# A change to a kernel

A Trainium2 kernel in Tile for eight cores. Each change is traced through the code before it is run; then its result is given, and at the end why.

## The inputs

From the reference program:

~~~python
kernel_name = 'mk_seq_postln_d1_jaxref_r8_eb6085'
_drawn_inputs = setup_float32
def setup_float32(seed: int=0):
    np.random.seed(seed)
    _w = jnp.asarray
    def _L0_attn_setup():
        import jax, jax.numpy as jnp
        import numpy as np
        MAX_DIST = 8
        GUIDANCE_WEIGHT = 0.4
        EPS_MAG = 1e-06
        EPS_COS = 1e-08
        EPS_WSUM = 1e-08
        key = jax.random.key(0)
        k1, k2 = jax.random.split(key)
        embeddings = jax.random.normal(k1, (4, 256, 128), dtype=jnp.float32)
        guidance_trajectories = jax.random.normal(k2, (64, 128), dtype=jnp.float32)
        return {'embeddings': embeddings, 'guidance_trajectories': guidance_trajectories}
    _L0_attn_in = _L0_attn_setup()
    def _L0_ffn_setup():
        import jax, jax.numpy as jnp
        import numpy as np
        B, S, D, F, E = (4, 256, 128, 512, 8)
        LN_EPS = 1e-05
        key = jax.random.key(0)
        ks = jax.random.split(key, 6)
        sc = 0.02
        return {'x': jax.random.normal(ks[0], (B, S, D), dtype=jnp.float32), 'Wr': jax.random.normal(ks[1], (D, E), dtype=jnp.float32) * sc, 'br': jnp.zeros((E,), jnp.float32), 'ln_g': jnp.ones((D,), jnp.float32), 'ln_b': jnp.zeros((D,), jnp.float32), 'W1': jax.random.normal(ks[2], (E, D, F), dtype=jnp.float32) * sc, 'b1': jnp.zeros((E, F), jnp.float32), 'W2': jax.random.normal(ks[3], (E, F, D), dtype=jnp.float32) * sc, 'b2': jnp.zeros((E, D), jnp.float32)}
    _L0_ffn_in = _L0_ffn_setup()
    _d = {'L0_attn_embeddings': _L0_attn_in['embeddings'], 'L0_attn_guidance_trajectories': _L0_attn_in['guidance_trajectories'], 'L0_ffn_Wr': _L0_ffn_in['Wr'], 'L0_ffn_br': _L0_ffn_in['br'], 'L0_ffn_ln_g': _L0_ffn_in['ln_g'], 'L0_ffn_ln_b': _L0_ffn_in['ln_b'], 'L0_ffn_W1': _L0_ffn_in['W1'], 'L0_ffn_b1': _L0_ffn_in['b1'], 'L0_ffn_W2': _L0_ffn_in['W2'], 'L0_ffn_b2': _L0_ffn_in['b2']}
    _x0 = _d['L0_attn_embeddings']
    _d['L0_attn_embeddings'] = jax.random.normal(jax.random.fold_in(jax.random.key(0), 1), (16, 256, 128), dtype=_x0.dtype)
    del _x0
    return _d
def setup_float32(seed=0):
    import zlib
    import numpy as np
    out = dict(_drawn_inputs(seed))
    spreads = {'L0_ffn_br': (0.0, 0.376),
     'L0_ffn_ln_g': (1.0, 0.6),
     'L0_ffn_ln_b': (0.0, 0.8),
     'L0_ffn_b1': (0.0, 0.8),
     'L0_ffn_b2': (0.0, 0.463)}
    factors = {'L0_ffn_Wr': 2.717, 'L0_ffn_W1': 4.831, 'L0_ffn_W2': 3.854}
    for name, (base, spread) in spreads.items():
        noise = np.random.default_rng([zlib.crc32(name.encode()), seed]).standard_normal(out[name].shape)
        drawn = base * np.exp(spread * noise) if base else spread * noise
        out[name] = jnp.asarray(drawn.astype(out[name].dtype))
    for name, factor in factors.items():
        out[name] = (out[name] * factor).astype(out[name].dtype)
    return out
def setup_inputs():
    return {k: jnp.asarray(v).astype(jnp.bfloat16) for k, v in setup_float32(0).items()}
~~~

## The kernel

This version passes the check below.

~~~python
import numpy as np
import ml_dtypes
from concourse import mybir
import concourse.bass as bass
from concourse.libnrt import logical_to_physical_core_id, PhysicalAddress, get_dma_mask_from_physical
F32 = mybir.dt.float32
BF = mybir.dt.bfloat16
U32 = mybir.dt.uint32
ACT = mybir.ActivationFunctionType
ALU = mybir.AluOpType
AX = mybir.AxisListType
def input_shard_spec():
    return {"L0_attn_embeddings": (("core_a", "core_b", "hbm"), None, None)}
def _consts():
    bf = ml_dtypes.bfloat16
    at = np.zeros((256, 256), np.float32)
    rs = np.ones(256, np.float32)
    for s in range(1, 256):
        w = min(s, 8)
        rs[s] = 10.0 * (w - 1) if w > 1 else 10.0
        for k in range(w):
            at[s - w + k, s] = (w - 1) + 9 * k if w > 1 else 1.0
    a = at.reshape(128, 2, 128, 2).transpose(0, 1, 3, 2).reshape(128, 512).astype(bf)
    cf = (1e-8 * rs.reshape(128, 2)).astype(np.float32)
    cf = np.concatenate([cf, np.arange(128, dtype=np.float32)[:, None], np.zeros((128, 1), np.float32)], 1)
    return a, cf
MASK_ON_EVAC = (0, 1, 2)
ORDER = (0, 3, 4, 1, 5, 2, 6, 7)
UNITS = ((0, 0), (3, 0), (0, 1), (3, 1), (4, 0), (1, 0), (4, 1), (1, 1), (5, 0), (5, 1), (2, 0), (6, 0), (2, 1), (6, 1), (7, 0), (7, 1))
AHEAD = 3
def kernel(tc, ins, outs):
    nc = tc.nc
    x, g = ins["L0_attn_embeddings"], ins["L0_attn_guidance_trajectories"]
    out = outs[0]
    V, S, T, P = nc.vector, nc.scalar, nc.tensor, nc.gpsimd
    at_np, cf_np = _consts()
    at_d = nc.inline_tensor(at_np, name="at")
    cf_d = nc.inline_tensor(cf_np, name="cf")
    E = mybir.EngineType
    with (
        tc.sbuf_pool(name="k", bufs=1) as k,
        tc.sbuf_pool(name="w", bufs=2) as w,
        tc.sbuf_pool(name="hsp", bufs=6) as hsp,
        tc.sbuf_pool(name="xmp", bufs=8) as xmp,
        tc.psum_pool(name="pa", bufs=7) as pa,
        tc.psum_pool(name="py", bufs=1) as py,
    ):
        gsb = k.tile([64, 128], BF, name="gsb")
        nc.sync.dma_start(out=gsb[:], in_=g[:, :])
        xt = k.tile([128, 2, 2, 128], BF, name="xt")
        nc.sync.dma_start(out=xt[:], in_=x.rearrange("b (p j) d -> p b j d", j=2))
        warm = k.tile([128, 2], F32, name="warm")
        V.memset(warm[:], 0.0)
        S.activation(warm[:, 1:2], warm[:, 0:1], ACT.Exp)
        wr = k.tile([128, 8], BF, name="wr")
        nc.sync.dma_start(out=wr[:], in_=ins["L0_ffn_Wr"][:, :])
        atb = k.tile([128, 512], BF, name="atb")
        nc.sync.dma_start(out=atb[:], in_=at_d[:])
        lg = k.tile([128, 2], BF, name="lg")
        nc.sync.dma_start(out=lg[:, 0:1], in_=ins["L0_ffn_ln_g"].rearrange("(p o) -> p o", o=1))
        nc.sync.dma_start(out=lg[:, 1:2], in_=ins["L0_ffn_ln_b"].rearrange("(p o) -> p o", o=1))
        w1 = k.tile([128, 8, 512], BF, name="w1")
        w2 = k.tile([128, 8, 4, 128], BF, name="w2")
        b1 = k.tile([1, 8, 512], BF, name="b1")
        for q in range(2):
            nc.sync.dma_start(out=w1[:, 4 * q:4 * q + 4, :], in_=ins["L0_ffn_W1"][4 * q:4 * q + 4].rearrange("e d f -> d e f"))
            if q == 0:
                nc.sync.dma_start(out=b1[:], in_=ins["L0_ffn_b1"].rearrange("(o e) f -> o e f", o=1))
        cf = k.tile([128, 4], F32, name="cf_sb")
        nc.sync.dma_start(out=cf[:], in_=cf_d[:])
        brb = k.tile([128, 8], BF, name="brb")
        nc.sync.dma_start(out=brb[:], in_=ins["L0_ffn_br"].rearrange("(o e) -> o e", o=1).broadcast_to([128, 8]))
        b2 = k.tile([8, 128], BF, name="b2")
        nc.sync.dma_start(out=b2[:], in_=ins["L0_ffn_b2"][:, :])
        for q in range(2):
            nc.sync.dma_start(out=w2[:, 4 * q:4 * q + 4], in_=ins["L0_ffn_W2"][4 * q:4 * q + 4].rearrange("e (p c) d -> p e c d", c=4))
        at = atb[:].rearrange("p (a j q) -> p a j q", a=2, j=2)
        epsr, iotap = cf[:, 0:2], cf[:, 2:3]
        ones = k.tile([128, 128], BF, name="ones")
        ident_t = k.tile([128, 128], BF, name="ident")
        shift_t = k.tile([128, 128], BF, name="shift")
        nident_t = k.tile([128, 128], BF, name="nident")
        ident, shift, nident = ident_t[:], shift_t[:], nident_t[:]
        mh = k.tile([128, 8], F32, name="mh")
        xTs = k.tile([128, 2, 2, 132], BF, name="xTs")
        xn = k.tile([128, 2, 2, 128], BF, name="xn")
        every = k.tile([128, 2, 8, 256], BF, name="every")
        junk = k.tile([128, 1024], F32, name="junk")
        gss = k.tile([64, 2], F32, name="gss")
        gn = k.tile([64, 128], BF, name="gn")
        gw = k.tile([128, 2, 72], BF, name="gw")
        gT = k.tile([128, 64], BF, name="gT")
        g4 = k.tile([64, 137], BF, name="g4")
        cw = k.tile([128, 8], F32, name="cw")
        xws = k.tile([128, 2, 2, 8], F32, name="xws")
        brf = k.tile([128, 8], F32, name="brf")
        mm = k.tile([128, 128], BF, name="mm")
        lgf = k.tile([128, 2], F32, name="lgf")
        wp = k.tile([128, 8, 512], BF, name="wp")
        yb = py.tile([128, 4, 128], F32, name="yb")
        D = [dict() for _ in range(2)]
        def warmup(n):
            wm = pa.tile([128, 512], F32, name="wm", tag="A")
            for _ in range(n):
                T.matmul(wm[:, 0:128], lhsT=ones[:], rhs=ones[:], start=True, stop=True, skip_group_check=True)
        def setup():
            V.memset(ones[:], 1.0)
            P.affine_select(ident, ones[:], pattern=[[-1, 128]], compare_op=ALU.is_equal, fill=0.0, base=0, channel_multiplier=1)
            V.tensor_scalar(nident, ident, -1.0, None, ALU.mult)
            P.affine_select(shift, ones[:], pattern=[[-1, 128]], compare_op=ALU.is_equal, fill=0.0, base=-1, channel_multiplier=1)
            P.memset(mh[:], -0.5)
            V.memset(xTs[:, :, 0, 128:132], 0.0)
            V.memset(xn[:, :, :, 0], 1.0)
            V.memset(g4[:, 128:129], 0.0)
        def gss_():
            V.scalar_tensor_tensor(junk[0:64, 0:128], gsb[:], 1.0, gsb[:], ALU.mult, ALU.mult, accum_out=gss[:, 0:1])
            V.tensor_scalar(gss[:, 0:1], gss[:, 0:1], 1e-16, None, ALU.max)
            P.tensor_tensor(gss[:, 1:2], gss[:, 0:1], mh[0:64, 0:1], ALU.pow)
        def front(h):
            d = D[h]
            d["pd"] = pd = pa.tile([128, 512], F32, name="pd", tag="A")
            d["dif"] = dif = pd[:, 0:256].rearrange("p (j d) -> p j d", j=2)
            T.matmul(dif, lhsT=nident, rhs=xt[:, h], start=True, stop=False, skip_group_check=True)
            for j in range(2):
                T.matmul(dif[:, j], lhsT=(shift if j else ident), rhs=xt[:, h, 1 - j, :], start=False, stop=True, skip_group_check=True)
            pt = pa.tile([128, 1024], BF, name="pt", tag="A")
            for j in range(2):
                T.transpose(pt[:, 128 * j:128 * j + 128], xt[:, h, j, :], ident)
            d["ss"] = ss = w.tile([128, 2], F32, name="ss")
            S.activation(junk[:, 256 * h:256 * h + 128], dif[:, 0], ACT.Square, accum_out=ss[:, 0:1])
            S.activation(junk[:, 256 * h + 128:256 * h + 256], dif[:, 1], ACT.Square, accum_out=ss[:, 1:2])
            V.tensor_copy(xTs[:, h, :, 0:128], pt[:, 0:256].rearrange("p (j q) -> p j q", j=2))
            sc = w.tile([128, 2], F32, name="sc")
            V.tensor_scalar(sc[:], ss[:], 1e-19, None, ALU.max)
            d["iv"] = iv = w.tile([128, 2], F32, name="iv")
            P.tensor_tensor(iv[:], sc[:], mh[:, 0:2], ALU.pow)
        def gprep():
            V.tensor_scalar(gn[:], gsb[:], gss[:, 1:2], 2.0, ALU.mult, ALU.mult)
            ptg = pa.tile([128, 1024], BF, name="ptg", tag="A")
            T.transpose(ptg[:, 0:64], gn[:], ident[0:64, 0:64])
            T.transpose(ptg[:, 64:128], gsb[:], ident[0:64, 0:64])
            V.tensor_copy(gw[:, 0, 0:64], ptg[:, 0:64])
            S.mul(gw[:, 1, 0:64], ptg[:, 0:64], -1.0)
            S.copy(gT[:], ptg[:, 64:128])
            V.tensor_copy(gw[:, 0, 64:72], wr[:])
            V.tensor_scalar(gw[:, 1, 64:72], wr[:], -1.0, None, ALU.mult)
        def gprep3():
            psg = pa.tile([128, 512], F32, name="psg", tag="A")
            T.matmul(psg[0:64, 0:8], lhsT=gT[:], rhs=wr[:], start=True, stop=True, skip_group_check=True)
            T.matmul(psg[:, 16:24], lhsT=ones[:], rhs=wr[:], start=True, stop=True, skip_group_check=True)
            for b in range(2):
                for j in range(2):
                    T.matmul(psg[:, 32 + 16 * b + 8 * j:40 + 16 * b + 8 * j], lhsT=xTs[:, b, j, 0:128], rhs=wr[:], start=True, stop=True, skip_group_check=True)
            V.tensor_scalar(g4[:, 0:128], gsb[:], 0.4, None, ALU.mult)
            V.tensor_scalar(g4[:, 129:137], psg[0:64, 0:8], 0.4, None, ALU.mult)
            V.tensor_scalar(cw[:], psg[:, 16:24], -1.0, None, ALU.mult)
            S.copy(xws[:].rearrange("p b j e -> p (b j e)"), psg[:, 32:64])
        def mprep():
            P.tensor_copy(lgf[:], lg[:])
            P.tensor_scalar(mm[:], ident, lgf[:, 0:1], None, ALU.mult)
            P.tensor_scalar(mm[0:1, :], ones[0:1, :], lgf[0:1, 0:1], -1.0, ALU.mult, ALU.mult)
            P.tensor_copy(mm[:, 0:1], lg[:, 1:2])
            P.tensor_copy(brf[:], brb[:])
        def wprep(i):
            e = ORDER[i]
            pw = pa.tile([128, 512], F32, name="pw", tag="A")
            T.matmul(pw[:], lhsT=mm[:], rhs=w1[:, e, :], start=True, stop=False)
            T.matmul(pw[:], lhsT=ident[0:1, :], rhs=b1[:, e, :], start=False, stop=True)
            if i % 2:
                S.copy(wp[:, e, :], pw[:])
            else:
                V.tensor_copy(wp[:, e, :], pw[:])
        def attn(h):
            d = D[h]
            dif, pd, ss, iv = d["dif"], d["pd"], d["ss"], d["iv"]
            dots = pd[:, 256:400].rearrange("p (j c) -> p j c", j=2)
            for j in range(2):
                hi = xTs[:, h, 1, 0:128] if j == 0 else xTs[:, h, 0, 1:129]
                T.matmul(dots[:, j], lhsT=hi, rhs=gw[:, 0, :], start=True, stop=False, skip_group_check=True)
                T.matmul(dots[:, j], lhsT=xTs[:, h, j, 0:128], rhs=gw[:, 1, :], start=False, stop=True, skip_group_check=True)
            inv = w.tile([128, 2], F32, name="inv")
            V.scalar_tensor_tensor(inv[:], ss[:], 1e-12, iv[:], ALU.is_gt, ALU.mult)
            mag = w.tile([128, 2], F32, name="mag")
            V.tensor_tensor(mag[:], ss[:], iv[:], ALU.mult)
            nm = w.tile([128, 2], F32, name="nm")
            V.tensor_reduce(nm[:], dots[:, :, 0:64], AX.X, ALU.max, negate=True)
            bi = w.tile([128, 2], F32, name="bi")
            V.tensor_tensor(bi[:], nm[:], inv[:], ALU.mult)
            c = w.tile([128, 2], F32, name="c")
            S.activation(c[:], mag[:], ACT.Tanh, scale=2.0)
            ex = w.tile([128, 2, 64], F32, name="ex")
            den = w.tile([128, 2], F32, name="den")
            for j in range(2):
                S.activation(ex[:, j], dots[:, j, 0:64], ACT.Exp, bias=bi[:, j:j + 1], scale=inv[:, j:j + 1], accum_out=den[:, j:j + 1])
            cs = w.tile([128, 2], F32, name="cs")
            V.scalar_tensor_tensor(cs[:], c[:], 0.6, inv[:], ALU.mult, ALU.mult)
            cn = w.tile([128, 2, 137], BF, name="cn")
            V.tensor_scalar(cn[:, 0, 0:128], dif[:, 0], cs[:, 0:1], None, ALU.mult)
            S.activation(cn[:, 1, 0:128], dif[:, 1], ACT.Copy, scale=cs[:, 1:2])
            P.tensor_copy(cn[:, :, 128], c[:])
            V.tensor_tensor(cn[:, :, 129:137], dots[:, :, 64:72], cs[:].rearrange("p (j o) -> p j o", o=1).broadcast_to([128, 2, 8]), ALU.mult)
            rd = w.tile([128, 2], F32, name="rd")
            V.reciprocal(rd[:], den[:])
            Q = w.tile([128, 2, 64], BF, name="Q")
            for j in range(2):
                V.tensor_scalar(Q[:, j], ex[:, j], rd[:, j:j + 1], c[:, j:j + 1], ALU.mult, ALU.mult)
            yield
            pn = pa.tile([128, 512], F32, name="pn", tag="A")
            num = pn[:, 0:274].rearrange("p (j c) -> p j c", j=2)
            paq = pa.tile([128, 512], F32, name="paq", tag="A")
            first = True
            for j in range(2):
                for a in range(2):
                    T.matmul(num[:, j], lhsT=at[:, a, j], rhs=cn[:, a], start=first, stop=False, skip_group_check=True)
                    first = False
            for a in range(2):
                T.matmul(paq[0:64, 0:256], lhsT=Q[:, a], rhs=at[:, a].rearrange("p j q -> p (j q)"), start=(a == 0), stop=(a == 1))
            aq = w.tile([64, 2, 128], BF, name="aq")
            S.copy(aq[:], paq[0:64, 0:256].rearrange("p (j q) -> p j q", j=2))
            yield
            for j in range(2):
                T.matmul(num[:, j], lhsT=aq[:, j], rhs=g4[:], start=False, stop=True, skip_group_check=True)
            rw = w.tile([128, 2], F32, name="rw")
            V.tensor_tensor(rw[:], num[:, :, 128], epsr, ALU.max)
            V.reciprocal(rw[:], rw[:])
            z = w.tile([128, 2, 128], F32, name="z")
            zw = w.tile([128, 2, 8], F32, name="zw")
            st = w.tile([128, 2, 6], F32, name="st")
            mv = w.tile([128, 2, 2], F32, name="mv")
            for j in range(2):
                V.scalar_tensor_tensor(z[:, j], num[:, j, 0:128], rw[:, j:j + 1], xt[:, h, j, :], ALU.mult, ALU.add)
            for j in range(2):
                V.bn_stats(st[:, j], z[:, j])
            for j in range(2):
                V.bn_aggr(mv[:, j], st[:, j])
            vv = w.tile([128, 2, 2], F32, name="vv")
            V.tensor_scalar(vv[:, 0], mv[:, :, 1], 1e-5, None, ALU.add)
            V.tensor_scalar(vv[:, 1], mv[:, :, 1], 1.0 + 1e-5, 1e-10, ALU.mult, ALU.add)
            rr = w.tile([128, 2, 2], F32, name="rr")
            P.tensor_tensor(rr[:, 0], vv[:, 0], mh[:, 0:2], ALU.pow)
            P.tensor_tensor(rr[:, 1], vv[:, 1], mh[:, 0:2], ALU.pow)
            d["x1"] = x1 = w.tile([128, 2, 128], F32, name="x1")
            for j in range(2):
                P.tensor_scalar(x1[:, j], z[:, j], mv[:, j, 0:1], rr[:, 0, j:j + 1], ALU.subtract, ALU.mult)
            for j in range(2):
                V.scalar_tensor_tensor(zw[:, j], num[:, j, 129:137], rw[:, j:j + 1], xws[:, h, j], ALU.mult, ALU.add)
            for j in range(2):
                V.scalar_tensor_tensor(zw[:, j], cw[:], mv[:, j, 0:1], zw[:, j], ALU.mult, ALU.add)
            lo = w.tile([128, 2, 8], F32, name="lo")
            for j in range(2):
                V.scalar_tensor_tensor(lo[:, j], zw[:, j], rr[:, 0, j:j + 1], brf[:], ALU.mult, ALU.add)
            m8 = w.tile([128, 2, 8], F32, name="m8")
            x8 = w.tile([128, 2, 8], U32, name="x8")
            for j in range(2):
                V.max(m8[:, j], lo[:, j])
            for j in range(2):
                V.max_index(x8[:, j], m8[:, j], lo[:, j])
            xi = w.tile([128, 2], BF, name="xi")
            V.tensor_copy(xi[:], x8[:, :, 0])
            nb = w.tile([128, 1], F32, name="nb")
            V.scalar_tensor_tensor(nb[:], mv[:, 0, 0:1], -1.0, rr[:, 1, 0:1], ALU.mult, ALU.mult)
            S.activation(xn[:, h, 0, 1:128], z[:, 0, 1:128], ACT.Identity, scale=rr[:, 1, 0:1], bias=nb[:])
            V.tensor_scalar(xn[:, h, 1, 1:128], z[:, 1, 1:128], mv[:, 1, 0:1], rr[:, 1, 1:2], ALU.subtract, ALU.mult)
            yield
            pmi = pa.tile([128, 512], F32, name="pmi", tag="A")
            for j in range(2):
                T.matmul(pmi[:, 128 * j:128 * j + 128], lhsT=xi[:, j:j + 1].broadcast_to([128, 128]), rhs=ident, start=True, stop=True, skip_group_check=True)
            pxn = pa.tile([128, 1024], BF, name="pxn", tag="A")
            for j in range(2):
                T.transpose(pxn[:, 128 * j:128 * j + 128], xn[:, h, j], ident)
            d["xnT"] = xnT = w.tile([128, 256], BF, name="xnT")
            S.copy(xnT[:], pxn[:, 0:256])
            d["mis"] = mis = w.tile([128, 256], BF, name="mis")
            S.copy(mis[:], pmi[:, 0:256])
            d["msk"] = msk = {}
            for e in ORDER:
                m = xmp.tile([128, 256], BF, name="m")
                msk[e] = m
                if e == ORDER[0]:
                    V.tensor_scalar(m[:], pmi[:, 0:256], float(e), None, ALU.is_equal)
                elif e == ORDER[1]:
                    V.scalar_tensor_tensor(m[:], mis[:], float(e), xnT[:], ALU.is_equal, ALU.mult)
                else:
                    V.tensor_scalar(m[:], mis[:], float(e), None, ALU.is_equal)
                    if e not in MASK_ON_EVAC:
                        P.tensor_tensor(m[:], m[:], xnT[:], ALU.mult)
                if e == ORDER[2]:
                    d["ohT"] = ohT = w.tile([8, 256], BF, name="ohT")
                    V.tensor_scalar(ohT[:], mis[0:8, :], iotap[0:8], None, ALU.is_equal)
            ngm = w.tile([128, 2], F32, name="ngm")
            V.tensor_scalar(ngm[:], m8[:, :, 0], -1.0, None, ALU.mult)
            el = w.tile([128, 2, 8], F32, name="el")
            gd = w.tile([128, 2], F32, name="gd")
            for j in range(2):
                S.activation(el[:, j], lo[:, j], ACT.Exp, bias=ngm[:, j:j + 1], accum_out=gd[:, j:j + 1])
            d["gate"] = gate = w.tile([128, 2], F32, name="gate")
            V.reciprocal(gate[:], gd[:])
            yield
        def ffn(h):
            d = D[h]
            xnT, msk, ohT = d["xnT"], d["msk"], d["ohT"]
            y = yb[:, 2 * h:2 * h + 2]
            hs = {}
            def second(i):
                e, u = UNITS[i]
                last = i == len(UNITS) - 1
                for j in range(2):
                    for c2 in range(2):
                        T.matmul(y[:, j], lhsT=hs[i][:, c2, 128 * j:128 * j + 128], rhs=w2[:, e, 2 * u + c2, :], start=False, stop=(last and c2 == 1), skip_group_check=True)
            for i, (e, u) in enumerate(UNITS):
                m = msk[e]
                ev = e in MASK_ON_EVAC
                src = xnT if ev else m
                hp = pa.tile([128, 2, 256], F32, name="hp", tag="A")
                for c2 in range(2):
                    T.matmul(hp[:, c2], lhsT=wp[:, e, 2 * u + c2::4], rhs=src[:], start=True, stop=True, skip_group_check=True)
                hs[i] = hsp.tile([128, 2, 256], BF, name="hs")
                if ev:
                    V.scalar_tensor_tensor(hs[i][:], hp[:], 0.0, m[:].rearrange("p (o t) -> p o t", o=1).broadcast_to([128, 2, 256]), ALU.max, ALU.mult)
                else:
                    S.activation(hs[i][:], hp[:], ACT.Relu)
                if i == AHEAD - 1:
                    for j in range(2):
                        T.matmul(y[:, j], lhsT=ohT[:, 128 * j:128 * j + 128], rhs=b2[:], start=(h == 0 and j == 0), stop=False, skip_group_check=True)
                if i >= AHEAD:
                    second(i - AHEAD)
                yield
            for i in range(len(UNITS) - AHEAD, len(UNITS)):
                second(i)
        def tail(h):
            d = D[h]
            y = yb[:, 2 * h:2 * h + 2]
            x2 = w.tile([128, 2, 128], F32, name="x2")
            st2 = w.tile([128, 2, 6], F32, name="st2")
            mv2 = w.tile([128, 2, 2], F32, name="mv2")
            for j in range(2):
                V.scalar_tensor_tensor(x2[:, j], y[:, j], d["gate"][:, j:j + 1], d["x1"][:, j], ALU.mult, ALU.add)
            for j in range(2):
                V.bn_stats(st2[:, j], x2[:, j])
            for j in range(2):
                V.bn_aggr(mv2[:, j], st2[:, j])
            v3 = w.tile([128, 2], F32, name="v3")
            V.tensor_scalar(v3[:], mv2[:, :, 1], 1e-5, None, ALU.add)
            r3 = w.tile([128, 2], F32, name="r3")
            P.tensor_tensor(r3[:], v3[:], mh[:, 0:2], ALU.pow)
            nb3 = w.tile([128, 2], F32, name="nb3")
            V.scalar_tensor_tensor(nb3[:], mv2[:, :, 0], -1.0, r3[:], ALU.mult, ALU.mult)
            V.tensor_scalar(every[:, h, 0, 0:128], x2[:, 0], mv2[:, 0, 0:1], r3[:, 0:1], ALU.subtract, ALU.mult)
            S.activation(every[:, h, 0, 128:256], x2[:, 1], ACT.Identity, scale=r3[:, 1:2], bias=nb3[:, 1:2])
        ov = out.rearrange("(r b) (p j) d -> p b r (j d)", r=8, j=2)
        def send(h):
            with tc.collective(replica_groups=[list(range(8))], shared_outs=[every[:, h]], sems=1, alternate_barrier_sems=bool(h)) as cc:
                recv = cc.sems[0]
                for arm in tc.SwitchCoreId([mybir.EngineType.Pool], n=128):
                    lgc = arm.logical
                    r = lgc % 8
                    tgt = logical_to_physical_core_id(lgc - r, 0, trn_type="TRN2")
                    pa_ = PhysicalAddress.from_phys(tgt)
                    if r:
                        mask = get_dma_mask_from_physical(arm.pa.phys, tgt)
                        cc.remote_dma(every[:, h, r, :], every[:, h, 0, :], remote_sem=recv, pid=pa_.pnc, routing_id=pa_.rid, dma_engine_mask=mask)
                    else:
                        cc.wait_entry_barrier(synchronizes=[every[:, h]])
                        cc.wait_inc(recv, 16 * 3 + 8 * 4, acquire=[every[:, h]])
            nc.sync.dma_start(out=ov[:, h], in_=every[:, h])
        with tc.manual_schedule(engines={E.PE, E.Pool}):
            setup()
            warmup(16)
            gss_()
            front(0)
            gprep()
            front(1)
            mprep()
            P.memset(every[:, :, 1:, :], 0.0)
            a0, a1 = attn(0), attn(1)
            next(a0)
            gprep3()
            next(a1)
            for i in range(3):
                wprep(i)
            next(a0)
            wprep(3)
            next(a1)
            wprep(4)
            next(a0)
            wprep(5)
            wprep(6)
            next(a1)
            wprep(7)
            next(a0)
            f0 = ffn(0)
            for _ in range(5):
                next(f0)
            next(a1)
            for _ in f0:
                pass
            tail(0)
            for _ in ffn(1):
                pass
        send(0)
        tail(1)
        send(1)
~~~

## The check

Each version is built for the chip and then run in the instruction-level simulator with its race detector on. The run must end, and the outputs must be finite and agree with the reference within bounds. A version can fail by a data race, a semaphore race, a deadlock, NaN or inf, wrong values, a read of memory that it has not written, or a refusal by the build. The simulator fills memory that was never written with NaN and refuses most reads of bytes that still belong to an earlier tile. Tile gives a tile its slot at its first write; tiles of one tag take their slots in the order in which the code first writes them, while other ready work may be reordered; a deadlock over slots is found when the kernel is built.

## Change 1, to the kernel above

~~~diff
--- before.py
+++ after.py
@@ -10,7 +10,8 @@
 ALU = mybir.AluOpType
 AX = mybir.AxisListType
 def input_shard_spec():
-    return {"L0_attn_embeddings": (("core_a", "core_b", "hbm"), None, None)}
+    ax = ("core_a", "core_b", "hbm")
+    return {"L0_attn_embeddings": (ax, None, None), "L0_ffn_W1": (ax, None, None), "L0_ffn_b1": (ax, None)}
 def _consts():
     bf = ml_dtypes.bfloat16
     at = np.zeros((256, 256), np.float32)
@@ -50,28 +51,24 @@
         xt = k.tile([128, 2, 2, 128], BF, name="xt")
         nc.sync.dma_start(out=xt[:], in_=x.rearrange("b (p j) d -> p b j d", j=2))
         warm = k.tile([128, 2], F32, name="warm")
-        V.memset(warm[:], 0.0)
-        S.activation(warm[:, 1:2], warm[:, 0:1], ACT.Exp)
         wr = k.tile([128, 8], BF, name="wr")
         nc.sync.dma_start(out=wr[:], in_=ins["L0_ffn_Wr"][:, :])
-        atb = k.tile([128, 512], BF, name="atb")
-        nc.sync.dma_start(out=atb[:], in_=at_d[:])
         lg = k.tile([128, 2], BF, name="lg")
         nc.sync.dma_start(out=lg[:, 0:1], in_=ins["L0_ffn_ln_g"].rearrange("(p o) -> p o", o=1))
         nc.sync.dma_start(out=lg[:, 1:2], in_=ins["L0_ffn_ln_b"].rearrange("(p o) -> p o", o=1))
-        w1 = k.tile([128, 8, 512], BF, name="w1")
-        w2 = k.tile([128, 8, 4, 128], BF, name="w2")
-        b1 = k.tile([1, 8, 512], BF, name="b1")
-        for q in range(2):
-            nc.sync.dma_start(out=w1[:, 4 * q:4 * q + 4, :], in_=ins["L0_ffn_W1"][4 * q:4 * q + 4].rearrange("e d f -> d e f"))
-            if q == 0:
-                nc.sync.dma_start(out=b1[:], in_=ins["L0_ffn_b1"].rearrange("(o e) f -> o e f", o=1))
+        w1 = k.tile([128, 512], BF, name="w1")
+        nc.sync.dma_start(out=w1[:], in_=ins["L0_ffn_W1"].rearrange("o d f -> d (o f)"))
+        b1 = k.tile([1, 512], BF, name="b1")
+        nc.sync.dma_start(out=b1[:], in_=ins["L0_ffn_b1"][:, :])
+        atb = k.tile([128, 512], BF, name="atb")
+        nc.sync.dma_start(out=atb[:], in_=at_d[:])
         cf = k.tile([128, 4], F32, name="cf_sb")
         nc.sync.dma_start(out=cf[:], in_=cf_d[:])
         brb = k.tile([128, 8], BF, name="brb")
         nc.sync.dma_start(out=brb[:], in_=ins["L0_ffn_br"].rearrange("(o e) -> o e", o=1).broadcast_to([128, 8]))
         b2 = k.tile([8, 128], BF, name="b2")
         nc.sync.dma_start(out=b2[:], in_=ins["L0_ffn_b2"][:, :])
+        w2 = k.tile([128, 8, 4, 128], BF, name="w2")
         for q in range(2):
             nc.sync.dma_start(out=w2[:, 4 * q:4 * q + 4], in_=ins["L0_ffn_W2"][4 * q:4 * q + 4].rearrange("e (p c) d -> p e c d", c=4))
         at = atb[:].rearrange("p (a j q) -> p a j q", a=2, j=2)
@@ -97,6 +94,8 @@
         mm = k.tile([128, 128], BF, name="mm")
         lgf = k.tile([128, 2], F32, name="lgf")
         wp = k.tile([128, 8, 512], BF, name="wp")
+        wmine = k.tile([128, 512], BF, name="wmine")
+        nrow = k.tile([1, 128], BF, name="nrow")
         yb = py.tile([128, 4, 128], F32, name="yb")
         D = [dict() for _ in range(2)]
         def warmup(n):
@@ -105,45 +104,58 @@
                 T.matmul(wm[:, 0:128], lhsT=ones[:], rhs=ones[:], start=True, stop=True, skip_group_check=True)
         def setup():
             V.memset(ones[:], 1.0)
+            V.memset(warm[:], 0.0)
+            S.activation(warm[:, 1:2], warm[:, 0:1], ACT.Exp)
             P.affine_select(ident, ones[:], pattern=[[-1, 128]], compare_op=ALU.is_equal, fill=0.0, base=0, channel_multiplier=1)
-            V.tensor_scalar(nident, ident, -1.0, None, ALU.mult)
             P.affine_select(shift, ones[:], pattern=[[-1, 128]], compare_op=ALU.is_equal, fill=0.0, base=-1, channel_multiplier=1)
             P.memset(mh[:], -0.5)
+            P.memset(every[:, 1, 1:6, :], 0.0)
+            V.tensor_scalar(nident, ident, -1.0, None, ALU.mult)
             V.memset(xTs[:, :, 0, 128:132], 0.0)
             V.memset(xn[:, :, :, 0], 1.0)
             V.memset(g4[:, 128:129], 0.0)
+            V.memset(nrow[:], -1.0)
+            V.memset(every[:, 0, 1:6, :], 0.0)
         def gss_():
             V.scalar_tensor_tensor(junk[0:64, 0:128], gsb[:], 1.0, gsb[:], ALU.mult, ALU.mult, accum_out=gss[:, 0:1])
             V.tensor_scalar(gss[:, 0:1], gss[:, 0:1], 1e-16, None, ALU.max)
             P.tensor_tensor(gss[:, 1:2], gss[:, 0:1], mh[0:64, 0:1], ALU.pow)
-        def front(h):
+            V.tensor_copy(gw[:, 0, 64:72], wr[:])
+            V.tensor_scalar(gw[:, 1, 64:72], wr[:], -1.0, None, ALU.mult)
+            V.tensor_scalar(g4[:, 0:128], gsb[:], 0.4, None, ALU.mult)
+        def front_pe(h):
             d = D[h]
             d["pd"] = pd = pa.tile([128, 512], F32, name="pd", tag="A")
             d["dif"] = dif = pd[:, 0:256].rearrange("p (j d) -> p j d", j=2)
             T.matmul(dif, lhsT=nident, rhs=xt[:, h], start=True, stop=False, skip_group_check=True)
             for j in range(2):
                 T.matmul(dif[:, j], lhsT=(shift if j else ident), rhs=xt[:, h, 1 - j, :], start=False, stop=True, skip_group_check=True)
-            pt = pa.tile([128, 1024], BF, name="pt", tag="A")
+            d["pt"] = pt = pa.tile([128, 1024], BF, name="pt", tag="A")
             for j in range(2):
                 T.transpose(pt[:, 128 * j:128 * j + 128], xt[:, h, j, :], ident)
+        def front_ss(h):
+            d = D[h]
+            dif = d["dif"]
             d["ss"] = ss = w.tile([128, 2], F32, name="ss")
             S.activation(junk[:, 256 * h:256 * h + 128], dif[:, 0], ACT.Square, accum_out=ss[:, 0:1])
             S.activation(junk[:, 256 * h + 128:256 * h + 256], dif[:, 1], ACT.Square, accum_out=ss[:, 1:2])
-            V.tensor_copy(xTs[:, h, :, 0:128], pt[:, 0:256].rearrange("p (j q) -> p j q", j=2))
+            V.tensor_copy(xTs[:, h, :, 0:128], d["pt"][:, 0:256].rearrange("p (j q) -> p j q", j=2))
+        def front_iv(h):
+            d = D[h]
             sc = w.tile([128, 2], F32, name="sc")
-            V.tensor_scalar(sc[:], ss[:], 1e-19, None, ALU.max)
+            V.tensor_scalar(sc[:], d["ss"][:], 1e-19, None, ALU.max)
             d["iv"] = iv = w.tile([128, 2], F32, name="iv")
             P.tensor_tensor(iv[:], sc[:], mh[:, 0:2], ALU.pow)
-        def gprep():
+        def gprep_a():
             V.tensor_scalar(gn[:], gsb[:], gss[:, 1:2], 2.0, ALU.mult, ALU.mult)
-            ptg = pa.tile([128, 1024], BF, name="ptg", tag="A")
+            D[0]["ptg"] = ptg = pa.tile([128, 1024], BF, name="ptg", tag="A")
             T.transpose(ptg[:, 0:64], gn[:], ident[0:64, 0:64])
             T.transpose(ptg[:, 64:128], gsb[:], ident[0:64, 0:64])
+        def gprep_b():
+            ptg = D[0]["ptg"]
             V.tensor_copy(gw[:, 0, 0:64], ptg[:, 0:64])
             S.mul(gw[:, 1, 0:64], ptg[:, 0:64], -1.0)
             S.copy(gT[:], ptg[:, 64:128])
-            V.tensor_copy(gw[:, 0, 64:72], wr[:])
-            V.tensor_scalar(gw[:, 1, 64:72], wr[:], -1.0, None, ALU.mult)
         def gprep3():
             psg = pa.tile([128, 512], F32, name="psg", tag="A")
             T.matmul(psg[0:64, 0:8], lhsT=gT[:], rhs=wr[:], start=True, stop=True, skip_group_check=True)
@@ -151,25 +163,25 @@
             for b in range(2):
                 for j in range(2):
                     T.matmul(psg[:, 32 + 16 * b + 8 * j:40 + 16 * b + 8 * j], lhsT=xTs[:, b, j, 0:128], rhs=wr[:], start=True, stop=True, skip_group_check=True)
-            V.tensor_scalar(g4[:, 0:128], gsb[:], 0.4, None, ALU.mult)
             V.tensor_scalar(g4[:, 129:137], psg[0:64, 0:8], 0.4, None, ALU.mult)
             V.tensor_scalar(cw[:], psg[:, 16:24], -1.0, None, ALU.mult)
             S.copy(xws[:].rearrange("p b j e -> p (b j e)"), psg[:, 32:64])
         def mprep():
-            P.tensor_copy(lgf[:], lg[:])
-            P.tensor_scalar(mm[:], ident, lgf[:, 0:1], None, ALU.mult)
-            P.tensor_scalar(mm[0:1, :], ones[0:1, :], lgf[0:1, 0:1], -1.0, ALU.mult, ALU.mult)
-            P.tensor_copy(mm[:, 0:1], lg[:, 1:2])
-            P.tensor_copy(brf[:], brb[:])
-        def wprep(i):
-            e = ORDER[i]
-            pw = pa.tile([128, 512], F32, name="pw", tag="A")
-            T.matmul(pw[:], lhsT=mm[:], rhs=w1[:, e, :], start=True, stop=False)
-            T.matmul(pw[:], lhsT=ident[0:1, :], rhs=b1[:, e, :], start=False, stop=True)
-            if i % 2:
-                S.copy(wp[:, e, :], pw[:])
-            else:
-                V.tensor_copy(wp[:, e, :], pw[:])
+            S.copy(lgf[:], lg[:])
+            S.mul(mm[:], ident, lgf[:, 0:1])
+            S.mul(mm[0:1, :], nrow[:], lgf[0:1, 0:1])
+            S.copy(mm[:, 0:1], lg[:, 1:2])
+        def wprep_pe():
+            D[0]["pw"] = pw = pa.tile([128, 512], F32, name="pw", tag="A")
+            T.matmul(pw[:], lhsT=mm[:], rhs=w1[:], start=True, stop=False)
+            T.matmul(pw[:], lhsT=ident[0:1, :], rhs=b1[:], start=False, stop=True)
+        def wprep_evac():
+            S.copy(wmine[:], D[0]["pw"][:])
+        def gather():
+            with tc.collective(replica_groups=[list(range(8))], shared_outs=[wp[:]], sems=1) as cc:
+                (recv,) = cc.sems
+                cc.remote_dma_broadcast_einops(wp[:], wmine[:], remote_sem=recv, repeat="R p f -> S p R f")
+                cc.wait_inc(recv, 16, acquire=[wp[:]])
         def attn(h):
             d = D[h]
             dif, pd, ss, iv = d["dif"], d["pd"], d["ss"], d["iv"]
@@ -192,6 +204,7 @@
             den = w.tile([128, 2], F32, name="den")
             for j in range(2):
                 S.activation(ex[:, j], dots[:, j, 0:64], ACT.Exp, bias=bi[:, j:j + 1], scale=inv[:, j:j + 1], accum_out=den[:, j:j + 1])
+            yield
             cs = w.tile([128, 2], F32, name="cs")
             V.scalar_tensor_tensor(cs[:], c[:], 0.6, inv[:], ALU.mult, ALU.mult)
             cn = w.tile([128, 2, 137], BF, name="cn")
@@ -199,6 +212,7 @@
             S.activation(cn[:, 1, 0:128], dif[:, 1], ACT.Copy, scale=cs[:, 1:2])
             P.tensor_copy(cn[:, :, 128], c[:])
             V.tensor_tensor(cn[:, :, 129:137], dots[:, :, 64:72], cs[:].rearrange("p (j o) -> p j o", o=1).broadcast_to([128, 2, 8]), ALU.mult)
+            yield
             rd = w.tile([128, 2], F32, name="rd")
             V.reciprocal(rd[:], den[:])
             Q = w.tile([128, 2, 64], BF, name="Q")
@@ -239,13 +253,11 @@
             rr = w.tile([128, 2, 2], F32, name="rr")
             P.tensor_tensor(rr[:, 0], vv[:, 0], mh[:, 0:2], ALU.pow)
             P.tensor_tensor(rr[:, 1], vv[:, 1], mh[:, 0:2], ALU.pow)
-            d["x1"] = x1 = w.tile([128, 2, 128], F32, name="x1")
-            for j in range(2):
-                P.tensor_scalar(x1[:, j], z[:, j], mv[:, j, 0:1], rr[:, 0, j:j + 1], ALU.subtract, ALU.mult)
             for j in range(2):
                 V.scalar_tensor_tensor(zw[:, j], num[:, j, 129:137], rw[:, j:j + 1], xws[:, h, j], ALU.mult, ALU.add)
             for j in range(2):
                 V.scalar_tensor_tensor(zw[:, j], cw[:], mv[:, j, 0:1], zw[:, j], ALU.mult, ALU.add)
+            yield
             lo = w.tile([128, 2, 8], F32, name="lo")
             for j in range(2):
                 V.scalar_tensor_tensor(lo[:, j], zw[:, j], rr[:, 0, j:j + 1], brf[:], ALU.mult, ALU.add)
@@ -272,6 +284,9 @@
             S.copy(xnT[:], pxn[:, 0:256])
             d["mis"] = mis = w.tile([128, 256], BF, name="mis")
             S.copy(mis[:], pmi[:, 0:256])
+            d["x1"] = x1 = w.tile([128, 2, 128], F32, name="x1")
+            for j in range(2):
+                P.tensor_scalar(x1[:, j], z[:, j], mv[:, j, 0:1], rr[:, 0, j:j + 1], ALU.subtract, ALU.mult)
             d["msk"] = msk = {}
             for e in ORDER:
                 m = xmp.tile([128, 256], BF, name="m")
@@ -284,9 +299,11 @@
                     V.tensor_scalar(m[:], mis[:], float(e), None, ALU.is_equal)
                     if e not in MASK_ON_EVAC:
                         P.tensor_tensor(m[:], m[:], xnT[:], ALU.mult)
-                if e == ORDER[2]:
+                if e == ORDER[1]:
                     d["ohT"] = ohT = w.tile([8, 256], BF, name="ohT")
                     V.tensor_scalar(ohT[:], mis[0:8, :], iotap[0:8], None, ALU.is_equal)
+                if e == ORDER[1] or h == 1:
+                    yield
             ngm = w.tile([128, 2], F32, name="ngm")
             V.tensor_scalar(ngm[:], m8[:, :, 0], -1.0, None, ALU.mult)
             el = w.tile([128, 2, 8], F32, name="el")
@@ -349,7 +366,7 @@
             S.activation(every[:, h, 0, 128:256], x2[:, 1], ACT.Identity, scale=r3[:, 1:2], bias=nb3[:, 1:2])
         ov = out.rearrange("(r b) (p j) d -> p b r (j d)", r=8, j=2)
         def send(h):
-            with tc.collective(replica_groups=[list(range(8))], shared_outs=[every[:, h]], sems=1, alternate_barrier_sems=bool(h)) as cc:
+            with tc.collective(replica_groups=[list(range(8))], shared_outs=[every[:, h]], sems=1, alternate_barrier_sems=not h) as cc:
                 recv = cc.sems[0]
                 for arm in tc.SwitchCoreId([mybir.EngineType.Pool], n=128):
                     lgc = arm.logical
@@ -363,40 +380,60 @@
                         cc.wait_entry_barrier(synchronizes=[every[:, h]])
                         cc.wait_inc(recv, 16 * 3 + 8 * 4, acquire=[every[:, h]])
             nc.sync.dma_start(out=ov[:, h], in_=every[:, h])
-        with tc.manual_schedule(engines={E.PE, E.Pool}):
+        allc = {E.PE, E.Pool, E.DVE, E.Activation}
+        with tc.manual_schedule(engines=allc):
             setup()
-            warmup(16)
+            warmup(20)
             gss_()
-            front(0)
-            gprep()
-            front(1)
+            front_pe(0)
+            front_ss(0)
+            front_pe(1)
+            gprep_a()
+            front_iv(0)
+            front_ss(1)
+            gprep_b()
+            front_iv(1)
             mprep()
-            P.memset(every[:, :, 1:, :], 0.0)
             a0, a1 = attn(0), attn(1)
             next(a0)
+            next(a0)
+            wprep_pe()
+            next(a1)
+            wprep_evac()
             gprep3()
-            next(a1)
-            for i in range(3):
-                wprep(i)
-            next(a0)
-            wprep(3)
-            next(a1)
-            wprep(4)
-            next(a0)
-            wprep(5)
-            wprep(6)
-            next(a1)
-            wprep(7)
+            V.memset(every[:, :, 6:, :], 0.0)
+            next(a0)
+            P.tensor_copy(brf[:], brb[:])
+        gather()
+        with tc.manual_schedule(engines=allc):
+            next(a1)
+            next(a0)
+            next(a1)
+            next(a0)
+            next(a1)
+            next(a0)
+            next(a1)
             next(a0)
             f0 = ffn(0)
-            for _ in range(5):
-                next(f0)
-            next(a1)
+            next(f0)
+            next(f0)
+            next(a1)
+            for _ in a0:
+                pass
+            n = 0
             for _ in f0:
+                n += 1
+                if n >= 3:
+                    next(a1, None)
+            for _ in a1:
                 pass
+            f1 = ffn(1)
+            for _ in range(4):
+                next(f1)
             tail(0)
-            for _ in ffn(1):
+            for _ in f1:
                 pass
         send(0)
-        tail(1)
+        with tc.manual_schedule(engines=allc):
+            tail(1)
         send(1)
~~~

### Trace

1. The hunks, in order.
 - `input_shard_spec` shards W1 to [1,128,512] and b1 to [1,512] per core.
 - Loads: `w1` is [128,512], `b1` is [1,512]; the `atb` load and the `w2` tile line move later.
 - New tiles: `wmine` [128,512] and `nrow` [1,128].
 - `setup`: warm-up activation moved in, `nrow` memset, `every` cleared in pieces.
 - `front` becomes `front_pe`/`front_ss`/`front_iv`; `gprep` becomes a and b; the `gw` and `g4` fills move to `gss_`.
 - `mprep` moves to ScalarE; `wprep` handles one expert; `gather` broadcasts `wmine` into `wp` with one semaphore.
 - `attn` gains yields; `x1` and `ohT` move; for h == 1 each mask yields.
 - `send` swaps its barrier parity.
 - Schedule: manual order now covers PE, Pool, DVE and Activation, in three blocks, with `gather` between the first two.

2. Weights. `S.mul(mm[:], ident, lgf[:, 0:1])` scales each row. Row 0 becomes `nrow` (-1) times lgf[0], as `ones` times lgf times -1 was before, and column 0 is then replaced by ln_b. The ScalarE takes a per-partition scale from a [128,1] operand according to the Trainium skill's ScalarE page, so the operand is legal. `nrow` is written in `setup`, `lgf` one line earlier. `pw` is one bank of 512 fp32. `wmine` is written by `wprep_evac` before `gather`. The values are unchanged.

3. Gather. Are all eight rows of `wp` filled, and does 16 count all arrivals? `repeat="R p f -> S p R f"` puts sender R in `wp[:, R, :]`, and core R holds expert R, as the `(r b)` output layout also assumes. A count of 16 fits 8 senders at 2 each, but the lines behind `remote_dma_broadcast_einops` are left out. Parity runs False, True, False over three collectives, so neighbours differ. No fault is shown by the printed lines.

4. Clears of `every`. Slots 1:6 for h=1 are on Pool, 1:6 for h=0 on DVE, and 6: for both on DVE. Together they cover 1..7, and slot 0 comes from `tail`. Closed.

5. Moved writes. `gw[:, :, 64:72]` is filled in `gss_` before `attn`. `g4` gets 0:128 in `gss_`, 128 in `setup` and 129:137 in `gprep3`, all before `num` reads it in the fourth stage. `brf` is copied before `lo`. `ohT` exists at ORDER[1], before `ffn(0)` starts. Closed.

6. Yields of `attn`: y1 after `ex`, y2 after `cn`, y3 after `Q`, y4 after `aq`, y5 after `zw`, y6 after `xn`. For h=0, y7 follows mask e=3, then comes the final yield. For h=1, y7..y14 follow the eight masks, then the final yield. Block 1 takes a0 to y3 and a1 to y1. Block 2 has four each, so a0 reaches y7 and a1 y5. Then two units of f0 run on masks 0 and 3, both present. `next(a1)` takes a1 to y6, and `for _ in a0` writes the other six masks. Every name is defined before use.

7. PSUM tag A, 7 slots. In code order: wm, pd0, pt0, pd1, pt1, ptg, pw, psg, pn0, paq0, pn1, paq1, pmi0, pxn0, hp... At psg, wm, pt0, pt1, ptg, pw and pd0 have had all their accesses earlier. At pn0, pd1 is finished by a1's y2. Each later tile is evacuated in its own stage. No hold-up. The `hsp` tag has 6 slots and at most 4 live tiles.

8. The `m` tag in `xmp`, 8 slots. h=0 takes all eight. Can h=1 obtain slots under the new interleaving? In the `for _ in f0` loop, trip n has just emitted unit i = n+1, and `next(a1, None)` starts at n=3. So h=1 mask number k (from 1) comes at n = k+2, after unit k+3.
 - k=1, after unit 4: mask 0 was finished at unit 2. Free.
 - k=2, after unit 5: mask 3 finished at unit 3. Free.
 - k=3, after unit 6: mask 4 finished at unit 6.
 - k=4, after unit 7: mask 1 finished at unit 7.
 - k=5, after unit 8: four are finished; mask 5 ends at unit 9. Its readers there are PE matmuls, since 5 is not in `MASK_ON_EVAC`, and PE can run ahead of DVE. So this waits and closes.

9. k=6, after unit 9: five are finished. Mask 2 is read on DVE at units 10 and 12, by `V.scalar_tensor_tensor(hs[i][:], hp[:], 0.0, m[:]...`. If slots go in rotation, DVE already waits here for its own later instruction. If any free slot serves, PE can still reach unit 13: second(9) needs only `hs[9]`, and the matmul of (6,1) precedes second(10). That releases mask 6, so k=6 might pass. Not yet certain.

10. k=7, after unit 10, under the free-slot reading: unit 10's evacuation precedes it on DVE, so PE passes second(10) and second(11) and issues the matmul of unit 15, (7,1), before second(12). Mask 7 is released. k=7 might pass too.

11. k=8, at n=10, after unit 11: seven h=1 masks occupy seven slots. The eighth is held by the h=0 mask for expert 2. Its last access is the DVE evacuation of unit 12, (2,1), emitted at n=11. The first write of the new mask is `V.tensor_scalar(m[:], mis[:], float(e), None, ALU.is_equal)`, also on DVE and earlier in code. DVE now belongs to `allc`, so it keeps code order. The write waits for a release that needs an instruction behind it on the same engine. No slot policy avoids this.

12. Was this cycle present before? There, `manual_schedule(engines={E.PE, E.Pool})` left DVE free to place the evacuations of `ffn(0)` before the late masks. The added DVE order closes the cycle.

13. Remaining places. `f1` starts after a1 is exhausted, and `tail(0)` follows four of its units; `gate` and `x1` exist by then. `tail(1)` in its own block follows `send(0)` on Pool. Nothing there comes earlier than step 11.

14. Weighing: the gather's count rests on unseen lines and is only possible trouble. The slot cycle on tag `m` follows from printed order with any slot choice, and is found while the kernel is being built. The forecast is a deadlock: eight h=1 masks requested before DVE has made its last read of the h=0 mask for expert 2.

Verdict before the run: it deadlocks (chance of passing: 6 in 100).

### Result

The version deadlocked.

~~~text
concourse.bass_interp.DeadlockException: Deadlock detected!
Tile m_600 (needed by I-601, InstTensorScalarPtr from kernel.py::299) is waiting for a slot of tag 'm' (without tag= or offset=, a tile's tag is its name) of pool 'xmp' (bufs=8); all of that tag's slots are held by m_464, m_518, m_529, m_542, m_554, m_565, m_577, m_588.
If the tiles on a line above must be live at the same time, raise bufs= for their tag or give some of them another tag.
Core 0, ins I-602, InstTensorTensor from kernel.py::301 deadlocked waiting for instruction I-601, InstTensorScalarPtr from kernel.py::299 to complete in instruction I-602
Core 0, ins I-607, InstTensorScalarPtr from kernel.py::336 deadlocked waiting for instruction I-601, InstTensorScalarPtr from kernel.py::299 to start in instruction I-607
Core 0, ins I-613, InstTensorScalarPtr from kernel.py::308 deadlocked waiting for instruction I-607, InstTensorScalarPtr from kernel.py::336 to start in instruction I-613
Core 0, ins I-616, InstActivation from kernel.py::312 deadlocked waiting for instruction I-613, InstTensorScalarPtr from kernel.py::308 to complete in instruction I-616
Core 0, ins I-617, InstActivation from kernel.py::312 deadlocked waiting for instruction I-613, InstTensorScalarPtr from kernel.py::308 to complete in instruction I-617
Core 0, ins I-617, InstActivation from kernel.py::312 deadlocked waiting for instruction I-616, InstActivation from kernel.py::312 to start in instruction I-617
Core 0, ins I-619, InstReciprocal from kernel.py::314 deadlocked waiting for instruction I-616, InstActivation from kernel.py::312 to complete in instruction I-619
Core 0, ins I-619, InstReciprocal from kernel.py::314 deadlocked waiting for instruction I-617, InstActivation from kernel.py::312 to complete in instruction I-619
Core 0, ins I-619, InstReciprocal from kernel.py::314 deadlocked waiting for instruction I-613, InstTensorScalarPtr from kernel.py::308 to start in instruction I-619
[cut]
~~~

## Trying a fix

Steps 8 and 11 found this: `m_600` is the eighth h=1 mask, refused a slot of the 8 in `xmp`. Seven later masks hold seven, and `m_464`, by that trace the expert 2 mask of h=0, holds the last until a later DVE instruction. A repair supplies slots for both halves' masks.

~~~diff
--- before.py
+++ after.py
@@ -43,5 +43,5 @@
         tc.sbuf_pool(name="w", bufs=2) as w,
         tc.sbuf_pool(name="hsp", bufs=6) as hsp,
-        tc.sbuf_pool(name="xmp", bufs=8) as xmp,
+        tc.sbuf_pool(name="xmp", bufs=16) as xmp,
         tc.psum_pool(name="pa", bufs=7) as pa,
         tc.psum_pool(name="py", bufs=1) as py,
~~~

Each half writes eight masks, so 16 slots let no mask wait for a release, and the interleaved order can stay. The extra cost is eight slots of 512 bytes, 4 KiB per partition, with the printed tiles together well below 100 KiB. The other `w`, `hsp` and PSUM tags show no matching cycle. The remaining risk is a fault hidden so far, chiefly in the gather or the collectives' barriers, which the deadlock kept from being tested. Chance of passing: 82 in 100.

The patched version passed the check.

The pass confirms that slots for both halves' masks remove the deadlock, and that the gather and barriers, until then untested, satisfy the check. It does not show that 16 is the least number, and the patched version was not run on a chip. The patch cures the fault for the check: the manual order and the interleaved masks stay. It gives up 4 KiB of SBUF per partition and no overlap.

## Why change 1 failed

A slot is handed over only when every access to the tile that holds it has finished. An engine under a manual order takes its instructions in code order, so a first write on it cannot wait for a slot whose release needs an instruction behind that write on the same engine. The rule for DVE comes from `allc`. Before the change, `manual_schedule(engines={E.PE, E.Pool})` protected the same mask lines, since DVE was free to place the late evacuations first.

On a chip. The build stops while the instructions are being ordered, so no program exists and nothing reaches a chip.

The trace in hindsight. Step 11 decided it, with step 12 naming the lost freedom. The run also settles the doubt of steps 9 and 10: the sixth and seventh h=1 masks did get slots.

Step 5, "reads it in the fourth stage": false, the `g4` matmul follows y4, so it is in the fifth. Step 7, "Each later tile is evacuated in its own stage": false for `pn`, first written after y3 and read after y4. Neither alters the finding.

Step 3 rested on left-out lines; the push adds 2 from each of 8 senders, 16 in all, and the patched version keeps that gather and passes.

To carry over. When a change puts another engine under a manual order, or interleaves a second batch of a tag into the first batch's consumption, check for each first write on a manually ordered engine that some slot can be released without an instruction behind that write on the same engine, whether that instruction is the last access itself or one that the last access waits for.
